# A change to a kernel

A Trainium2 kernel in raw Bass. Each change is traced through the code before it is run; then its result is given, and at the end why.

## The inputs

From the reference program:

~~~python
kernel_name = 'mk_decoder_preln_d2_seqx_r4_38a69a'
~~~

The reference program's inputs, by name, type and shape:

~~~text
x: float32 [8, 256, 256]
ctx_768: float32 [8, 256, 192]
L0_attn_Wq: float32 [4, 256, 256]
L0_attn_bq: float32 [4, 256]
L0_attn_Wk: float32 [4, 256, 256]
L0_attn_bk: float32 [4, 256]
L0_attn_Wv: float32 [4, 256, 256]
L0_attn_bv: float32 [4, 256]
L0_attn_Wo: float32 [4, 256, 256]
L0_attn_bo: float32 [4, 256]
L0_attn_W1: float32 [4, 256, 1024]
L0_attn_b1: float32 [4, 1024]
L0_attn_W2: float32 [4, 1024, 256]
L0_attn_b2: float32 [4, 256]
L0_attn_g1: float32 [4, 256]
L0_attn_be1: float32 [4, 256]
L0_attn_g2: float32 [4, 256]
L0_attn_be2: float32 [4, 256]
L0_attn_gf: float32 [256]
L0_attn_bef: float32 [256]
L0_xattn_Wv: float32 [128, 256]
L0_xattn_bv: float32 [128]
L0_xattn_Wt: float32 [128, 192]
L0_xattn_bt: float32 [128]
L0_ffn_gate_w: float32 [256, 8]
L0_ffn_w0: float32 [256, 256]
L0_ffn_b0: float32 [256]
L0_ffn_w1: float32 [256, 256]
L0_ffn_b1: float32 [256]
L1_attn_in_proj_w: float32 [1024, 256]
L1_attn_in_proj_b: float32 [1024]
L1_attn_conv_w: float32 [512, 1, 4]
L1_attn_conv_b: float32 [512]
L1_attn_x_proj_w: float32 [96, 512]
L1_attn_dt_proj_w: float32 [512, 64]
L1_attn_dt_proj_b: float32 [512]
L1_attn_out_proj_w: float32 [256, 512]
L1_attn_out_proj_b: float32 [256]
L1_attn_A_log: float32 [512, 16]
L1_attn_D: float32 [512]
L1_xattn_Wq: float32 [256, 512]
L1_xattn_Wk: float32 [192, 512]
L1_xattn_Wv: float32 [192, 512]
L1_xattn_Wo: float32 [512, 256]
L1_xattn_bo: float32 [256]
L1_ffn_Wr: float32 [256, 8]
L1_ffn_br: float32 [8]
L1_ffn_W1: float32 [8, 256, 1024]
L1_ffn_b1: float32 [8, 1024]
L1_ffn_W2: float32 [8, 1024, 256]
L1_ffn_b2: float32 [8, 256]
~~~

## The kernel

This version passes the check below. Parts that the changes do not touch are left out, as marked.

~~~python
import numpy as np
import concourse.bass as bass
from concourse import mybir
from contextlib import ExitStack
F32 = mybir.dt.float32
BF16 = mybir.dt.bfloat16
I32 = mybir.dt.int32
ALU = mybir.AluOpType
ACT = mybir.ActivationFunctionType
AX = mybir.AxisListType.X
P = 128
B, S, D = 8, 256, 256
N = B * S
NT = N // P
KC = D // P
PAIRS = B // 2
TT = 4
W = TT * P
L, H, HD, FF = 4, 16, 16, 1024
# ... lines 20 to 23 left out
HX, CT, E0 = 128, 192, 8
DI, NS, DTR, KCONV = 512, 16, 64, 4
PARTS, BC = 3, 2 * NS
IC = DI // P
NG = 2
UNITS = NS // NG * IC
QH, QD = 8, 64
QI = QH * QD
# ... lines 32 to 50 stand in the diff
    c[:, C_ID:C_ID + P] = np.eye(P)
    c[:, C_TRI:C_TRI + P] = i[None, :] >= i[:, None]
    c[:, C_STRICT:C_STRICT + P] = i[None, :] > i[:, None]
# ... lines 54 to 59 stand in the diff
    c[:, C_ROW:C_ROW + BC] = (i % BC)[:, None] == np.arange(BC)[None, :]
    return c
class Steps:
    def __init__(self, eng, sem):
        self.eng, self.sem, self.base, self.n = eng, sem, 0, 0
# ... lines 65 to 70 left out
    def at(self, done):
        self.base, self.n = self.start + done, 0
# ... lines 73 to 75 left out
    def mark(self, ins):
        self.n += 1
        ins.then_inc(self.sem, 1)
        return self.base + self.n
    def passed(self, count):
        self.eng.wait_ge(self.sem, count)
    def after(self, ins):
        self.passed(self.mark(ins))
    def apart(self, ins):
        self.n += 1
        ins.then_inc(self.sem, 1)
        hold(self.eng, self.sem, self.base + self.n)
def hold(eng, sem, value):
    eng.wait_ge(sem, value)
    eng.sem_inc(HELD[0], 1)
HELD = [None]
def attention_and_ffn(eng, body):
    body(0, (0, 0), None)
    with eng.Fori(0, L - 1) as l:
        with eng.Fori(0, PAIRS - 1) as p:
# ... lines 96 to 103 stand in the diff
        body(q + 1, q)
    body(None, PAIRS - 1)
class Arena:
    def __init__(self, tile, at):
        self.tile, self.at, self.top = tile, at, at
# ... lines 109 to 117 left out
def decoder(nc, t, out):
    ctx = ExitStack()
    def sem(name):
        return ctx.enter_context(nc.semaphore(name))
    ts = bass.ts
# ... lines 123 to 125 left out
    xst = keep(NT, D)
    hst = keep(NT, D)
    const = keep(C_ALL)
# ... lines 129 to 131 left out
    strict, ones = const[:, C_STRICT:C_STRICT + P], const[:, C_ONES:C_ONES + P]
    mhalf, slot0 = const[:, C_MHALF:C_MHALF + TT], const[:, C_SLOT:C_SLOT + 8]
    head_mask = const[:, C_BD:C_BD + KC * P]
    bc_parts = ctx.enter_context(nc.sbuf_tensor("bc_parts", [PARTS * BC, W], BF16))
# ... lines 136 to 159 left out
    w_sv, w_st = a(KC, HX), a(2, HX)
# ... lines 161 to 166 left out
    conv_b, dt_b, skip = cols[:, 26:30], cols[:, 30:34], cols[:, 34:38]
    rows2 = a(4 * D + 2 * D + NE)
    r_gf, r_bef, r_out, r_xo = (rows2[:, i * D:(i + 1) * D] for i in range(4))
# ... lines 170 to 174 left out
    xc, xn, xnT = a(TT, D), a(TT, D), a(KC, W)
    ctxT = a(2, W)
    STAGE = a.at
    vT, tT, vsq, tsq, tn, vn, dn = a(W), a(W), a(W), a(W), a(W), a(TT), a(TT, D)
# ... lines 179 to 182 left out
    zs, xs, dt, dtx = a(IC, W), a(IC, W), a(IC, W), a(IC, W)
    dtr, bc = a(W, rows=DTR), a(W, rows=PARTS * BC)
# ... lines 185 to 187 left out
    dA, uh = [a(NG, W) for _ in range(2)], [a(NG, W) for _ in range(2)]
# ... lines 189 to 192 left out
    soft_e, soft_l, soft_d, soft_r = chunks_at(units_at), chunks_at(units_at + IC * W), dtx, chunks_at(late + 2 * NG * W)
    xr, xrT = uh[0].rearrange("p n (t d) -> p (n t) d", d=D), dA[0]
# ... lines 195 to 201 left out
    picked, before, rank = a(NT, NE), a(NT, NE), a(NT, NE)
# ... lines 203 to 214 left out
    pa = [ctx.enter_context(nc.psum_tensor(f"pa{i}", [P, 512], F32)) for i in range(4)]
# ... lines 216 to 218 left out
    const_in, x_in = sem("const_in"), [sem(f"x_in{p}") for p in range(PAIRS)]
# ... lines 220 to 222 left out
    var_ready, rstd_ready = sem("var_ready"), sem("rstd_ready")
    h_ready, hbuf_ready, xb_ready = sem("h_ready"), sem("hbuf_ready"), sem("xb_ready")
# ... lines 225 to 237 left out
    w_in_2, ctx_in, a_exp, a_ready = sem("w_in_2"), sem("ctx_in"), sem("a_exp"), sem("a_ready")
    xn_ready, xc_ready, x_kept, xf_kept = sem("xn_ready"), sem("xc_ready"), sem("x_kept"), sem("xf_kept")
    tr2_done, tr2_out = sem("tr2_done"), sem("tr2_out")
    vt_done, vt_ready, nrm_done, nrm_ready, dots_done = (sem(n) for n in ("vt_done", "vt_ready", "nrm_done", "nrm_ready", "dots_done"))
    gate_done, gl_ready, ge_ready, pair_done, eb_ready, sil_ready = (
        sem(n) for n in ("gate_done", "gl_ready", "ge_ready", "pair_done", "eb_ready", "sil_ready"))
    in_done, in_out, conv_ready, xs_ready, xp_done, xp_out = (
        sem(n) for n in ("in_done", "in_out", "conv_ready", "xs_ready", "xp_done", "xp_out"))
    dtp_done, soft_ready, dt_ready, bc_done, bc_out = (sem(n) for n in ("dtp_done", "soft_ready", "dt_ready", "bc_done", "bc_out"))
    da_ready, scan_done, hc_ready, ysum_done, yg_ready, proj_done = (
        sem(n) for n in ("da_ready", "scan_done", "hc_ready", "ysum_done", "yg_ready", "proj_done"))
    qkv_done, qkv_out, s2_done, nm_ready, pexp_ready = (sem(n) for n in ("qkv_done", "qkv_out", "s2_done", "nm_ready", "pexp_ready"))
    pT_done, pT_out, av2_done, at2_ready, wo2_done = (sem(n) for n in ("pT_done", "pT_out", "av2_done", "at2_ready", "wo2_done"))
    route_done, wo2_out = sem("route_done"), sem("wo2_out")
    lost_ready, start_ready = sem("lost_ready"), sem("start_ready")
# ... lines 253 to 259 stand in the diff
    we_in, xg_in, down3_done, ye_ready, ye_kept = ([sem(f"{n}{j}") for j in range(2)] for n in ("we_in", "xg_in", "down3_done", "ye_ready", "ye_kept"))
    back_in, final_ready = [sem(f"back_in{p}") for p in range(PAIRS)], sem("final_ready")
    HELD[0] = sem("held")
# ... lines 263 to 269 stand in the diff
    def two(tile, s):
        return tile[:, 2 * s:2 * s + 2, :]
    block = ctx.enter_context(nc.Block())
    @block.sync
    def _(sp):
        sp.dma_start(const, t["consts"]).then_inc(const_in, 16)
        for p in range(PAIRS):
            sp.dma_start(xst[:, TT * p:TT * p + TT, :],
                         t["x"][p * W:(p + 1) * W, :].rearrange("(t p) d -> p t d", p=P)).then_inc(x_in[p], 16)
        def layer_weights(l, first):
            def after(sem, per_pair):
                if not first:
                    sp.wait_ge(sem, l * PAIRS * per_pair)
# ... lines 283 to 299 left out
            if not first:
                sp.wait_ge(h_ready, 2 * PAIRS + 2 * l * PAIRS)
# ... lines 302 to 306 left out
        for dst, name in ((w_sv, "sim_wv"), (w_gate, "gate"), (w_pair, "pair_w"), (w_in, "ssm_in"), (w_xp, "ssm_xp"),
                          (w_out, "ssm_out"), (w_r, "L1_ffn_Wr")):
            sp.dma_start(dst, t[name].rearrange("(k p) n -> p k n", p=P)).then_inc(w_in_2, 16)
        sp.dma_start(w_st[:, 0, :], t["sim_wt"][0:P, :]).then_inc(w_in_2, 16)
        sp.dma_start(w_st[0:CT - P, 1, :], t["sim_wt"][P:CT, :]).then_inc(w_in_2, 16)
        for dst, name in ((w_dt, "ssm_dt"), (cols, "cols"), (acol, "a_log")):
            sp.dma_start(dst, t[name]).then_inc(w_in_2, 16)
# ... lines 314 to 329 left out
        sp.wait_ge(logits_ready, PAIRS)
# ... lines 331 to 349 left out
        for p in range(PAIRS):
            sp.wait_ge(final_ready, TT * p + TT)
            sp.dma_start(out[p * W:(p + 1) * W, :].rearrange("(t p) d -> p t d", p=P), xst[:, TT * p:TT * p + TT, :]).then_inc(out_done, 16)
        sp.wait_ge(out_done, 16 * PAIRS)
    @block.gpsimd
    def _(pool):
        step = Steps(pool, pool_step)
        def deviations(n, c, k):
            hold(pool, var_ready, n)
            step.apart(nc.gpsimd.tensor_scalar(ve[:, c:c + k], mv[:, c:c + k, 1], LN_EPS, None, ALU.add))
            nc.gpsimd.tensor_tensor(rstd[:, c:c + k], ve[:, c:c + k], mhalf[:, 0:k], ALU.pow).then_inc(rstd_ready, 1)
        nc.gpsimd.memset(zero, 0.0).then_inc(zero_ready, 1)
        hold(pool, const_in, 16)
        step.enter()
        deviations(1, 0, TT)
        pool.wait_ge(h_ready, 2)
        nc.gpsimd.tensor_copy(hbuf, hst[:, 0:TT, :]).then_inc(hbuf_ready, 1)
        with pool.Fori(1, PAIRS) as p:
            step.at(p)
# ... lines 369 to 375 stand in the diff
            if attn and ffn:
                hold(pool, h_ready, 2 * n + 2)
# ... lines 378 to 387 stand in the diff
                    hold(pool, r1_ready, 2 * m + 2)
                nc.gpsimd.tensor_tensor(xb, hst[:, ts(p, TT), :], row(V_BO, TT), ALU.add).then_inc(xb_ready, 1)
            if ffn:
                hold(pool, ln2_in, 16 * lf + 16)
                for s in range(2):
# ... lines 393 to 417 stand in the diff
                                                    ALU.mult).then_inc(u_ready, 1)
                    deviations(GROUPS + groups + k + 1, 0, TT)
# ... lines 420 to 426 stand in the diff
        pool.wait_ge(zeroed, 16 * 4)
        pool.wait_ge(places_ready, 1)
        pool.wait_ge(xf_kept, PAIRS + 1)
        for i in range(NT):
            for k in range(2):
                nc.gpsimd.indirect_dma_start(
                    out=rows_to, out_offset=bass.IndirectOffsetOnAxis(ap=into[k][:, i:i + 1], axis=0), in_=hst[:, i, :], in_offset=None,
# ... lines 434 to 440 left out
        for i in range(NT):
            for k in range(2):
                nc.gpsimd.indirect_dma_start(
                    out=back[:, 2 * i + k, :], out_offset=None, in_=rows_back,
                    in_offset=bass.IndirectOffsetOnAxis(ap=outof[k][:, i:i + 1], axis=0),
# ... lines 446 to 452 stand in the diff
                nc.scalar.copy(dst, src).then_inc(tr_out, 1)
            if attn:
                for k in range(KC):
                    evacuate(k, hT[:, k, :], pt[k][:, :])
                for j in range(2 * KC):
                    act.wait_ge(min_ready, 4 * n + j + 1)
                    nc.scalar.activation(expq[:, j, :], expq[:, j, :], ACT.Exp).then_inc(exp_ready, 1)
            if ffn:
                for s in range(2):
                    act.wait_ge(ytr_done, 2 * m + s + 1)
                    nc.scalar.copy(yT[:, :, s * S:(s + 1) * S], pt[s][:, :].rearrange("p (k t) -> p k t", k=KC)).then_inc(ytr_out, 1)
                act.wait_ge(w1_in, 32 * ffn[0] + 32)
            for half in range(2):
                if ffn:
                    for i in range(FM // 2 * half, FM // 2 * (half + 1)):
                        act.wait_ge(up_done, FM * m + i + 1)
                        nc.scalar.activation(gT[:, i, :], pa[i % 4][:, :], ACT.Gelu, bias=b1[:, i:i + 1]).then_inc(gelu_ready, 1)
                if attn and half == 0:
                    for s in range(2):
                        evacuate(2 + s, ktok[:, s, :], pt[s][:, 0:D])
            def weighed(tile):
                act.wait_ge(av_done, 4 * n + tile + 1)
                nc.scalar.copy(num[tile % 2], po[tile % 2][:, :].rearrange("p (b q) -> p b q", b=H // HB)).then_inc(num_out, 1)
            def attention_evacuated(s):
                evacuate(4 + s, attT[:, :, s * S:(s + 1) * S], pt[s][:, :].rearrange("p (k t) -> p k t", k=KC))
            if not ffn:
                act.wait_ge(zeroed, 16 * 4)
            if attn:
                weighed(0)
                weighed(1)
                act.wait_ge(numT_done, 4 * n + 1)
                weighed(2)
                act.wait_ge(numT_done, 4 * n + 2)
                weighed(3)
                attention_evacuated(0)
                attention_evacuated(1)
        attention_and_ffn(act, layer)
        a_ = nc.scalar.activation
        step = Steps(act, act_step)
        act.wait_ge(w_in_2, W2_IN)
        a_(acol, acol, ACT.Exp).then_inc(a_exp, 1)
        step.enter()
        def mixer(p, q):
            def input_transposed(k):
                for s in range(2):
                    act.wait_ge(tr2_done, TR2 * p + k + s + 1)
                    nc.scalar.copy(xnT[:, :, s * S:(s + 1) * S], pt[s][:, :].rearrange("p (k t) -> p k t", k=KC)).then_inc(tr2_out, 1)
            def row_copied(g, k):
                act.wait_ge(bc_done, 32 * p + 2 * NG * g + k + 1)
                if k == 0 and g >= 2:
                    act.wait_ge(hc_ready, UNITS * p + IC * (g - 1))
# ... lines 504 to 516 stand in the diff
                    bank = (pt[r % 2], pa[2 + r % 2], pa[r % 4])[r // 4]
                    nc.scalar.copy((kT, vv, qT)[r // 4][:, r % 4, :], bank[:, :]).then_inc(qkv_out, 1)
            def cross(i):
# ... lines 520 to 535 left out
                if i % 8 == 3 and i >= 11:
                    act.wait_ge(at2T_done, 4 * q + (i - 11) // 8 + 1)
# ... lines 538 to 551 stand in the diff
                for i in range(TT):
                    act.wait_ge(eb_ready, TT * p + i + 1)
                    a_(eb[:, i, :], eb[:, i, :], ACT.Silu).then_inc(sil_ready, 1)
                input_transposed(4)
                if q is not None:
                    act.wait_ge(xf_kept, q + 1)
                for m in range(2 * IC):
                    act.wait_ge(in_done, 8 * p + m + 1)
                    if m < IC:
                        a_(xpad[:, m, :, 3:3 + S], pa[m % 4][:, :].rearrange("p (s t) -> p s t", s=2), ACT.Identity,
                           bias=in_b[:, m:m + 1]).then_inc(in_out, 1)
                    else:
                        a_(zs[:, m - IC, :], pa[m % 4][:, :], ACT.Silu, bias=in_b[:, m:m + 1]).then_inc(in_out, 1)
                for c in range(IC):
                    act.wait_ge(conv_ready, IC * p + c + 1)
                    a_(xs[:, c, :], xs[:, c, :], ACT.Silu).then_inc(xs_ready, 1)
                act.wait_ge(xp_done, 2 * p + 2)
                nc.scalar.copy(dtr, pa[0][0:DTR, :]).then_inc(xp_out, 1)
# ... lines 570 to 587 stand in the diff
                if p is not None and i == UNITS + 2:
                    projected(0, 4)
                if p is not None and i < UNITS:
                    decay(i)
                j = i - 1
                if p is not None and 0 <= j < UNITS - IC:
# ... lines 594 to 600 left out
            if q is not None:
                for s in range(2):
                    act.wait_ge(xrT_done, 2 * q + s + 1)
                    nc.scalar.copy(xrT[:, :, s * S:(s + 1) * S], pt[s][:, :].rearrange("p (k t) -> p k t", k=KC)).then_inc(xrT_out, 1)
        ssm_and_cross(act, mixer)
        act.wait_ge(lt_ready, 1)
        a_(gexp, gexp, ACT.Exp).then_inc(gexp_ready, 1)
        with act.Fori(0, NE // 2) as q:
            for j in range(2):
                for s in range(2):
                    act.wait_ge(tr3_done, 4 * q + 2 * j + s + 1)
                    nc.scalar.copy(xgT[:, :, s * S:(s + 1) * S], pt[s][:, :].rearrange("p (k t) -> p k t", k=KC)).then_inc(tr3_out, 1)
                act.wait_ge(we_in[j], 64 * q + 64)
                for m in range(EF // P):
                    act.wait_ge(up3_done, 16 * q + 8 * j + m + 1)
                    a_(gTe[:, m, :], pa[m % 4][:, :], ACT.Gelu, bias=b1e[j][:, m:m + 1]).then_inc(gelu3_ready, 1)
    @block.vector
    def _(dve):
        step = Steps(dve, dve_step)
        v = nc.vector
        def normalise(n, c, src, dst):
            for i, one in enumerate(src):
                last = v.bn_stats(out=stats[:, c + i, :], in_=one)
            step.apart(last)
            for i in range(len(src)):
                last = v.bn_aggr(out=mv[:, c + i, :], in_=stats[:, c + i, :])
            last.then_inc(var_ready, 1)
            dve.wait_ge(rstd_ready, n)
            for i, one in enumerate(src):
                last = v.tensor_scalar(dst[i], one, mv[:, c + i, 0:1], rstd[:, c + i:c + i + 1], ALU.subtract, ALU.mult)
            return last
# ... lines 632 to 635 left out
        def first_rows(p):
            step.at(p)
            at = [bass.ds(p * TT + i, 1) for i in range(TT)]
            normalise(p + 1, 0, [xst[:, j, :].rearrange("p a d -> p (a d)") for j in at],
                      [hst[:, j, :].rearrange("p a d -> p (a d)") for j in at]).then_inc(h_ready, 2)
        dve.wait_ge(x_in[0], 16)
        first_rows(0)
        for p in range(1, PAIRS):
            dve.wait_ge(x_in[p], 16)
        with dve.Fori(1, PAIRS) as p:
# ... lines 646 to 654 stand in the diff
                step.apart(last)
                for i in (2 * s, 2 * s + 1):
# ... lines 657 to 663 stand in the diff
                step.after(v.tensor_tensor(two(dst, s), two(dst, s), row(gamma, 2), ALU.mult))
            if ffn:
                lf, pf = ffn
                dve.wait_ge(xb_ready, m + 1)
                dve.wait_ge(h_ready, 2 * PAIRS + 2 * m)
# ... lines 669 to 676 left out
                for s in range(2):
                    scaled(s, s, r1, y, V_G1)
                    v.tensor_tensor(two(y, s), two(y, s), row(V_BE1, 2), ALU.add).then_inc(y_ready, 1)
            if attn:
# ... lines 681 to 692 left out
                v.tensor_scalar(kE, kf, const[:, C_EVEN:C_EVEN + 1], None, ALU.mult).then_inc(keo_ready, 1)
                v.tensor_scalar(kO, kf, const[:, C_ODD:C_ODD + 1], None, ALU.mult).then_inc(keo_ready, 1)
# ... lines 695 to 706 left out
            def mask_scores(tile):
                if tile >= 2:
                    dve.wait_ge(av_done, 4 * n + tile - 1)
                for g in range(4):
                    i = 4 * tile + g
                    dve.wait_ge(sc_done, 16 * n + i + 1)
                    v.tensor_tensor(scm[:, i % 8, :, :], pa[g][:, :].rearrange("p (h q) -> p h q", h=4),
                                    tri.unsqueeze(1).broadcast_to([P, 4, P]), ALU.mult).then_inc(scm_ready, 1)
            def divide(tile):
# ... lines 716 to 719 left out
                v.tensor_tensor(att[:, tile, :].rearrange("p (h e) -> p h e", h=H), num[:, :, 0:HD],
                                den[:, tile, :].unsqueeze(2).broadcast_to([P, H, HD]), ALU.mult).then_inc(att_ready, 1)
            def ffn_residual(s):
                dve.wait_ge(down_done, 2 * m + s + 1)
                dve.wait_ge(yb_ready, 2 * m + s + 1)
                v.tensor_tensor(two(r1, s), po[s][:, :].rearrange("p (t d) -> p t d", t=2), two(yb, s), ALU.add).then_inc(down_out, 1)
                dve.wait_ge(down_out, 2 * m + s + 1)
                statistics(s, r1)
            def ffn_normalised(s):
                scaled(2 + s, s, r1, r1, V_G2)
                v.tensor_tensor(hst[:, bass.ds(pf * TT + 2 * s, 2), :], two(r1, s), row(V_BE2, 2), ALU.add).then_inc(h_ready, 1)
# ... lines 731 to 743 left out
            if attn:
                mask_scores(3)
                divide(1)
            if ffn:
                ffn_normalised(1)
# ... lines 749 to 757 stand in the diff
        v.tensor_copy(row_of_bc[:, :], const[0:PARTS * BC, C_ROW:C_ROW + BC]).then_inc(sel_row_ready, 1)
        v.tensor_scalar(acol, acol, -1.0, None, ALU.mult).then_inc(a_ready, 1)
        dve.wait_ge(a_ready, 1)
        step.enter()
        def mixer(p, q):
            step.at((SSM_STEPS * p if p is not None else SSM_STEPS * PAIRS) + (CROSS_STEPS * q if q is not None else 0))
# ... lines 764 to 772 stand in the diff
                    dve.wait_ge(s2_done, 16 * q + u + 1)
                    step.after(v.tensor_reduce(mx[:, u % 4, :], bank_score[:, :].rearrange("p (b j) -> p b j", b=2), AX, ALU.max))
                    v.tensor_scalar(nm[:, u % 4, :], mx[:, u % 4, :], -SCALE, None, ALU.mult).then_inc(nm_ready, 1)
                if i % 8 == 0 and i >= 8:
# ... lines 777 to 779 left out
                    v.tensor_tensor(at2.rearrange("p (h d) -> p h d", h=QH), bank_av[:, :].rearrange("p (h d) -> p h d", h=QH),
                                    sm[:, tile, :].unsqueeze(2).broadcast_to([P, QH, QD]), ALU.mult).then_inc(at2_ready, 1)
                if i % 8 == 3 and i >= 11:
# ... lines 783 to 785 left out
                    if tile == 0:
                        dve.wait_ge(x_kept, q + 2)
                    v.tensor_tensor(row_of, bank_score[:, 0:D], row_of, ALU.add).then_inc(wo2_out, 1)
            def unit(i):
                g, c = i // IC, i % IC
# ... lines 791 to 801 stand in the diff
                if c == 0:
# ... lines 803 to 827 stand in the diff
                step.after(v.tensor_reduce(gmax, gates, AX, ALU.max))
                v.tensor_tensor(lg, gates, gmax.unsqueeze(2).broadcast_to([P, TT, E0]), ALU.subtract).then_inc(gl_ready, 1)
# ... lines 830 to 850 left out
                for tap in range(KCONV):
                    for c in range(IC):
                        if tap == 0:
                            dve.wait_ge(in_out, 8 * p + c + 1)
                        at = KCONV - 1 - tap
# ... lines 856 to 866 left out
                step.after(v.tensor_tensor(bc, pt[1][0:PARTS * BC, :], bc_parts[:, :], ALU.subtract))
                for k in range(1, PARTS):
# ... lines 869 to 891 stand in the diff
                elif i:
                    cross(i - 1)
            if q is not None:
                cross(UNITS - 1)
            if p is not None:
                for c in range(IC):
                    dve.wait_ge(ysum_done, UNITS * p + UNITS - IC + c + 1)
                    step.after(v.scalar_tensor_tensor(dtx[:, c, :], xs[:, c, :], skip[:, c:c + 1], pa[c][:, :], ALU.mult, ALU.add))
                    v.tensor_tensor(dtx[:, c, :], dtx[:, c, :], zs[:, c, :], ALU.mult).then_inc(yg_ready, 1)
            if q is not None:
                cross(UNITS)
            if p is not None:
                for s in range(2):
                    dve.wait_ge(proj_done, 2 * p + s + 1)
                    step.after(v.tensor_tensor(two(xc, s), pa[s][:, :].rearrange("p (t d) -> p t d", t=2), two(xc, s), ALU.add))
                v.tensor_tensor(xc, xc, wide(r_out, TT), ALU.add).then_inc(xc_ready, 1)
                dve.wait_ge(xc_ready, p + 1)
                normalised(4)
            if q is not None:
                cross(UNITS + 3)
# ... lines 912 to 918 stand in the diff
            assert step.n == (SSM_STEPS if p is not None else 0) + (CROSS_STEPS if q is not None else 0), step.n
        ssm_and_cross(dve, mixer)
        step.at(PAIRS * (SSM_STEPS + CROSS_STEPS))
        def each(row):
            return row.unsqueeze(2).broadcast_to([P, NT, NE])
        dve.wait_ge(logits_ready, PAIRS)
# ... lines 925 to 936 left out
        v.tensor_tensor(gexp, lt[1], lt[0], ALU.subtract).then_inc(lt_ready, 1)
# ... lines 938 to 958 left out
        def experts_out(q, first):
            for j in range(2):
# ... lines 961 to 963 left out
                for s in range(2):
                    dve.wait_ge(down3_done[j], 2 * q + s + 1)
                    v.tensor_tensor(two(ye[j], s), po[s][:, :].rearrange("p (t d) -> p t d", t=2),
                                    b2e[j].unsqueeze(1).broadcast_to([P, 2, D]), ALU.add).then_inc(ye_ready[j], 1)
# ... lines 968 to 970 left out
        dve.wait_ge(x_kept, PAIRS + 1)
        for i in range(NT):
            if i % TT == 0:
                dve.wait_ge(back_in[i // TT], 16 * 2 * TT)
            step.after(v.scalar_tensor_tensor(xst[:, i, :], back[:, 2 * i, :], gate[0][:, i:i + 1], xst[:, i, :], ALU.mult, ALU.add))
            v.scalar_tensor_tensor(xst[:, i, :], back[:, 2 * i + 1, :], gate[1][:, i:i + 1], xst[:, i, :], ALU.mult, ALU.add).then_inc(final_ready, 1)
    @block.tensor
    def _(pe):
        mm = nc.tensor.matmul
# ... lines 980 to 986 stand in the diff
                    for g in range(4):
# ... lines 988 to 991 left out
                        last = mm(pa[g][:, ts(e, P)], keys, qf[ts(g, 32), c, ts(tile, P)], start=True, stop=True)
                        if e == 3:
                            last.then_inc(sc_done, 1)
            def weigh(tile):
# ... lines 996 to 1000 left out
                for b in range(H // HB):
                    c, half = b // 2, b % 2
# ... lines 1003 to 1131 left out
        def mixer(p, q):
            def input_transposed(k, n):
                pe.wait_ge(xn_ready, XN * p + n)
                for s in range(2):
                    if k:
                        pe.wait_ge(tr2_out, TR2 * p + k + s - 1)
                    for c in range(KC):
                        for i in range(2):
                            last = transposed(pt[s][:, ts(2 * c + i, P)], xn[:, 2 * s + i, ts(c, P)])
                    last.then_inc(tr2_done, 1)
                pe.wait_ge(tr2_out, TR2 * p + k + 2)
# ... lines 1143 to 1183 left out
            def projections(first, end):
                for r in range(first, end):
                    m = r % 4
                    bank = (pt[r % 2], pa[2 + r % 2], pa[m])[r // 4][:, :]
                    if r in (2, 3, 6, 7):
                        pe.wait_ge(qkv_out, 12 * p + r - 1)
                    if r >= 10:
                        pe.wait_ge(qkv_out, 12 * p + 8)
                    if r < 4:
                        mm(bank, w_k[:, 0, ts(m, P)], ctxT[:, 0, :], start=True, stop=False)
                        last = mm(bank, w_k[0:CT - P, 1, ts(m, P)], ctxT[0:CT - P, 1, :], start=False, stop=True)
                    elif r < 8:
                        mm(bank, ctxT[:, 0, ts(m, P)], w_v[:, 0, :], start=True, stop=False)
                        last = mm(bank, ctxT[0:CT - P, 1, ts(m, P)], w_v[0:CT - P, 1, :], start=False, stop=True)
                    else:
                        for c in range(KC):
                            last = mm(bank, w_q[:, c, ts(m, P)], xnT[:, c, :], start=c == 0, stop=c == KC - 1)
                    last.then_inc(qkv_done, 1)
# ... lines 1202 to 1204 left out
            def cross(i):
# ... lines 1206 to 1216 left out
                if i % 8 == 3 and i >= 11:
                    tile = i // 8 - 1
                    pe.wait_ge(at2T_out, 4 * q + tile + 1)
                    pe.wait_ge(pexp_ready, 16 * q + min(4 * tile + 6, 16))
                    for c in range(QC):
# ... lines 1222 to 1240 stand in the diff
                    last.then_inc(dots_done, 1)
                input_transposed(2, 2)
                for i in range(TT):
                    for c in range(KC):
                        last = mm(pa[0][:, ts(i, E0)], xnT[:, c, ts(i, P)], w_gate[:, c, :], start=c == 0, stop=c == KC - 1)
# ... lines 1246 to 1262 left out
                for c in range(IC):
                    last = mm(pt[1][0:PARTS * BC, :], w_xp[:, c, DTR:], xs[:, c, :], start=c == 0, stop=c == IC - 1)
                last.then_inc(xp_done, 1)
                pe.wait_ge(xp_out, 2 * p + 2)
                for c in range(IC):
                    mm(pa[c][:, :], w_dt[:, ts(c, P)], dtr, start=True, stop=True).then_inc(dtp_done, 1)
                pe.wait_ge(bc_split, p + 1)
# ... lines 1270 to 1276 stand in the diff
                j = i + 1
                if p is not None and j < UNITS - IC:
                    row_spread(j // IC + 1, j % IC)
                if q is not None:
                    cross_scores(i)
                if p is not None and i:
                    state_sum(i - 1)
                if q is not None:
# ... lines 1285 to 1297 stand in the diff
            if q is not None:
                pe.wait_ge(wo2_out, 4 * q + 4)
            if p is not None:
                projections(4, 8)
                pe.wait_ge(qkv_out, 12 * p + 4)
                input_transposed(6, 4)
                projections(8, 12)
            if q is not None:
                pe.wait_ge(xr_ready, q + 1)
# ... lines 1307 to 1324 left out
        mm(pa[1][:, 0:NT * NE], ones, flat_sel, start=True, stop=True).then_inc(rank_done, 1)
# ... lines 1326 to 1401 left out
~~~

## The check

Each version is built for the chip and then run in the instruction-level simulator with its race detector on. The run must end, and the outputs must be finite and agree with the reference within bounds. A version can fail by a data race, a semaphore race, a deadlock, NaN or inf, wrong values, a read of memory that it has not written, or a refusal by the build. The simulator fills memory that was never written with NaN and refuses most reads of bytes that still belong to an earlier tile.

## Change 1, to the kernel above

~~~diff
--- before.py
+++ after.py
@@ -32,19 +32,22 @@
 QC = QI // P
 NE, EF, CAP = 8, 1024, N * 2 // 8
 SIM_EPS = 1e-8
-DECAY_TOP = 1.0 - 2.0 ** -24
-DECAY_HALF = -2.0 ** -16
+NORM_MIN = 1e-30
+DECAY_TOP = 1.0 - 2.0 ** -15
+DECAY_MID = DECAY_TOP + 2.0 ** -16 - 2.0 ** -24
 DECAY_GRID = 384.0
 SCALE = QD ** -0.5
 ATTN_STEPS, FFN_STEPS = 9, 12
-SSM_STEPS, CROSS_STEPS = 113, 22
-ACT_STEPS = 2
+END_STEPS = 5
+SSM_STEPS, CROSS_STEPS = 81, 22
+ACT_STEPS = UNITS
 CROSS_SLOTS = 36
 C_ID, C_TRI, C_STRICT, C_ONES, C_BD = 0, 128, 256, 384, 512
 C_EVEN = C_BD + KC * P
 C_ODD, C_MHALF, C_SLOT = C_EVEN + 1, C_EVEN + 2, C_EVEN + 6
 C_ROW = C_SLOT + 8
-C_ALL = C_ROW + BC
+C_MID = C_ROW + BC
+C_ALL = C_MID + 1
 def shape_constants():
     c = np.zeros((P, C_ALL), np.float32)
     i = np.arange(P)
@@ -54,6 +57,7 @@
     c[:, C_ONES:C_ONES + P] = 1.0
     c[:, C_BD:C_BD + KC * P] = (i // HD)[:, None] == (np.arange(KC * P) // VA)[None, :]
     c[:, C_EVEN] = (i // HD) % 2 == 0
+    c[:, C_MID] = DECAY_MID
     c[:, C_ODD] = (i // HD) % 2 == 1
     c[:, C_MHALF:C_MHALF + 4] = -0.5
     c[:, C_SLOT:C_SLOT + 8] = 512.0 * np.arange(8)
@@ -96,8 +100,8 @@
             body(l * PAIRS + p + 1, (l, p + 1), (l, p))
         body(l * PAIRS + PAIRS, (l + 1, 0), (l, PAIRS - 1))
     with eng.Fori(0, PAIRS - 1) as p:
-        body((L - 1) * PAIRS + p + 1, (L - 1, p + 1), (L - 1, p))
-    body(L * PAIRS, None, (L - 1, PAIRS - 1))
+        body((L - 1) * PAIRS + p + 1, (L - 1, p + 1), (L - 1, p), p)
+    body(L * PAIRS, None, (L - 1, PAIRS - 1), PAIRS - 1)
 def ssm_and_cross(eng, body):
     body(0, None)
     with eng.Fori(0, PAIRS - 1) as q:
@@ -253,7 +257,7 @@
     u_ready, dtx_ready, bc_split, sel_row_ready = sem("u_ready"), sem("dtx_ready"), sem("bc_split"), sem("sel_row_ready")
     at2T_done, at2T_out = sem("at2T_done"), sem("at2T_out")
     xr_ready, xrT_done, xrT_out = sem("xr_ready"), sem("xrT_done"), sem("xrT_out")
-    soft_e_ready, soft_u_ready = sem("soft_e_ready"), sem("soft_u_ready")
+    soft_e_ready, soft_u_ready, abs_ready, relu_ready = sem("soft_e_ready"), sem("soft_u_ready"), sem("abs_ready"), sem("relu_ready")
     logits_ready, sel_ready, rank_done, lt_ready, gexp_ready, places_ready = (
         sem(n) for n in ("logits_ready", "sel_ready", "rank_done", "lt_ready", "gexp_ready", "places_ready"))
     scattered, tr3_done, tr3_out, up3_done, gelu3_ready = (sem(n) for n in ("scattered", "tr3_done", "tr3_out", "up3_done", "gelu3_ready"))
@@ -263,7 +267,7 @@
     V_BV, V_BO, V_G1, V_BE1, V_B2, V_G2, V_BE2 = range(7)
     LAYERS_DONE = 2 * PAIRS * (L + 1)
     W2_IN, CROSS_W_IN = 16 * 13, 16 * 6
-    GROUPS = PAIRS + 4 * L * PAIRS
+    GROUPS = PAIRS + 4 * L * PAIRS + PAIRS
     TR2, XN = 8, 4
     def row(i, n):
         return vecs[:, i, :].unsqueeze(1).broadcast_to([P, n, D])
@@ -369,7 +373,7 @@
             deviations(p + 1, 0, TT)
         step.at(PAIRS)
         step.enter()
-        def layer(n, attn, ffn):
+        def layer(n, attn, ffn, end=None):
             m = n - 1
             if attn:
                 la, p = attn
@@ -378,10 +382,11 @@
                 hold(pool, tr_done, 6 * m + 2)
                 nc.gpsimd.tensor_copy(hbuf, hst[:, ts(p, TT), :]).then_inc(hbuf_ready, 1)
             if ffn:
-                step.at(m * 4)
+                groups = 4 * m if end is None else 4 * m + end
+                step.at(groups)
                 lf = ffn[0]
                 for s in range(2):
-                    deviations(PAIRS + 4 * m + s + 1, 2 * s, 2)
+                    deviations(PAIRS + groups + s + 1, 2 * s, 2)
             if attn:
                 hold(pool, bvo_in, 16 * la + 16)
                 if ffn:
@@ -393,25 +398,28 @@
                     hold(pool, y_ready, 2 * m + s + 1)
                     nc.gpsimd.tensor_tensor(two(yb, s), two(y, s), row(V_B2, 2), ALU.add).then_inc(yb_ready, 1)
                 for s in range(2):
-                    deviations(PAIRS + 4 * m + 2 + s + 1, 2 * s, 2)
+                    deviations(PAIRS + groups + 2 + s + 1, 2 * s, 2)
+                if end is not None:
+                    deviations(PAIRS + groups + 5, 0, TT)
         attention_and_ffn(pool, layer)
-        step.at(L * PAIRS * 4)
+        step.at(L * PAIRS * 4 + PAIRS)
         pool.sem_inc(x_kept, 1)
         pool.sem_inc(xf_kept, 1)
         step.enter()
         def mixer(p, q):
-            groups = 0 if q is None else 6 * q + 5
+            groups = 0 if q is None else 5 * q + 4
             step.at(groups)
             if p is not None:
-                for k in range(5):
-                    if k == 4:
-                        hold(pool, dtx_ready, p + 1)
+                for k in range(4):
+                    if k == 3:
                         for i in range(UNITS):
                             g, c = i // IC, i % IC
                             hold(pool, da_ready, UNITS * p + i + 1)
-                            nc.gpsimd.memset(dA[i % 2].rearrange("p n (s t) -> p (n s) t", s=2)[:, :, 0], 0.0).then_inc(start_ready, 1)
+                            nc.gpsimd.memset(dA[i % 2].rearrange("p n (s t) -> p (n s) t", s=2)[:, :, 0], DECAY_TOP).then_inc(start_ready, 1)
                             if i >= len(uh):
                                 hold(pool, ysum_done, UNITS * p + i - len(uh) + 1)
+                            if i in (0, 2):
+                                hold(pool, dtx_ready, 2 * p + 1 + i // 2)
                             if c == 0:
                                 hold(pool, bc_out, 32 * p + 2 * NG * (g + 1))
                             nc.gpsimd.tensor_tensor(uh[i % len(uh)], dtx[:, c, :].unsqueeze(1).broadcast_to([P, NG, W]), Bs[g % 2],
@@ -420,7 +428,7 @@
                 hold(pool, xc_ready, p + 1)
                 nc.gpsimd.tensor_copy(xst[:, ts(p, TT), :], xc).then_inc(x_kept, 1)
             if q is not None:
-                deviations(GROUPS + groups + (6 if p is not None else 1), 0, TT)
+                deviations(GROUPS + groups + (5 if p is not None else 1), 0, TT)
                 hold(pool, xr_ready, q + 1)
                 nc.gpsimd.tensor_copy(hst[:, ts(q, TT), :], xr).then_inc(xf_kept, 1)
         ssm_and_cross(pool, mixer)
@@ -446,7 +454,7 @@
                     bounds_check=NE * CAP - 1, oob_is_err=False).then_inc(back_in[i // TT], 16)
     @block.scalar
     def _(act):
-        def layer(n, attn, ffn):
+        def layer(n, attn, ffn, end=None):
             m = n - 1
             def evacuate(k, dst, src):
                 act.wait_ge(tr_done, 6 * n + k + 1)
@@ -504,13 +512,14 @@
                 nc.scalar.copy((Bs, Cs)[k % 2][g % 2][:, k // 2, :], bank_row[:, :]).then_inc(bc_out, 1)
             def decay(i):
                 g, c = i // IC, i % IC
-                if i < 2:
-                    act.wait_ge(dt_ready, 2 * p + 2)
-                else:
+                if i < IC:
+                    act.wait_ge(dt_ready, 2 * p + 1 + i // 2)
+                if i >= 2:
                     act.wait_ge(scan_done, UNITS * p + i - 1)
                 for n in range(NG):
                     last = a_(dA[i % 2][:, n, :], dt[:, c, :], ACT.Exp, scale=acol[:, c, NG * g + n:NG * g + n + 1])
-                last.then_inc(da_ready, 1)
+                step.after(last)
+                a_(dA[i % 2], dA[i % 2], ACT.Relu, scale=-1.0, bias=const[:, C_MID:C_MID + 1]).then_inc(da_ready, 1)
             def projected(first, end):
                 for r in range(first, end):
                     act.wait_ge(qkv_done, 12 * p + r + 1)
@@ -538,14 +547,14 @@
                     nc.scalar.copy(at2T, bank_tr[:, :].rearrange("p (k t) -> p k t", k=QC)).then_inc(at2T_out, 1)
             if p is not None:
                 step.at(ACT_STEPS * p)
-                input_transposed(0)
-                for i, (full, square) in enumerate(((vT, vsq), (tT, tsq))):
-                    act.wait_ge(vt_done, 2 * p + i + 1)
+                for k, (i, full, square, norm, of) in enumerate(((1, tT, tsq, tn, pa[3][:, :]), (0, vT, vsq, vn, pa[2][:, 0:TT]))):
+                    if k:
+                        input_transposed(0)
+                    act.wait_ge(vt_done, 2 * p + k + 1)
                     a_(full, pa[i][:, :], ACT.Identity, bias=sim_b[:, i:i + 1]).then_inc(vt_ready, 1)
                     a_(square, pa[i][:, :], ACT.Square, bias=sim_b[:, i:i + 1]).then_inc(vt_ready, 1)
-                act.wait_ge(nrm_done, p + 1)
-                a_(vn, pa[2][:, 0:TT], ACT.Sqrt).then_inc(nrm_ready, 1)
-                a_(tn, pa[3][:, :], ACT.Sqrt).then_inc(nrm_ready, 1)
+                    act.wait_ge(nrm_done, 2 * p + k + 1)
+                    a_(norm, of, ACT.Sqrt).then_inc(nrm_ready, 1)
                 input_transposed(2)
                 act.wait_ge(gl_ready, p + 1)
                 a_(lg, lg, ACT.Exp).then_inc(ge_ready, 1)
@@ -570,18 +579,14 @@
                 nc.scalar.copy(bc_parts[:, :], pt[1][0:PARTS * BC, :]).then_inc(xp_out, 1)
                 for c in range(IC):
                     act.wait_ge(dtp_done, IC * p + c + 1)
-                    a_(soft_e[:, c, :], pa[c][:, :], ACT.Abs, bias=dt_b[:, c:c + 1])
-                    last = a_(dt[:, c, :], pa[c][:, :], ACT.Relu, bias=dt_b[:, c:c + 1])
-                step.after(last)
+                    a_(soft_e[:, c, :], pa[c][:, :], ACT.Abs, bias=dt_b[:, c:c + 1]).then_inc(abs_ready, 1)
+                act.wait_ge(abs_ready, IC * p + IC)
                 halves = [slice(0, IC // 2), slice(IC // 2, IC)]
                 for half in halves:
                     a_(soft_e[:, half], soft_e[:, half], ACT.Exp, scale=-1.0).then_inc(soft_e_ready, 1)
                 for k, half in enumerate(halves):
                     act.wait_ge(soft_u_ready, 2 * p + k + 1)
-                    last = a_(soft_l[:, half], soft_d[:, half], ACT.Ln)
-                step.after(last)
-                for half in halves:
-                    a_(soft_r[:, half], soft_l[:, half], ACT.Exp, scale=-1.0).then_inc(soft_ready, 1)
+                    a_(soft_l[:, half], soft_d[:, half], ACT.Ln).then_inc(soft_ready, 1)
                 for k in range(2 * NG):
                     row_copied(0, k)
             for i in range(CROSS_SLOTS):
@@ -646,9 +651,10 @@
             first_rows(p)
         step.at(PAIRS)
         step.enter()
-        def layer(n, attn, ffn):
+        def layer(n, attn, ffn, end=None):
             m = n - 1
-            step.at(n * ATTN_STEPS + m * FFN_STEPS if ffn else 0)
+            ended = 0 if end is None else end
+            step.at(n * ATTN_STEPS + m * FFN_STEPS + ended * END_STEPS if ffn else 0)
             def statistics(s, rows):
                 for i in (2 * s, 2 * s + 1):
                     last = v.bn_stats(out=stats[:, i, :], in_=rows[:, i, :])
@@ -657,7 +663,7 @@
                     last = v.bn_aggr(out=mv[:, i, :], in_=stats[:, i, :])
                 last.then_inc(var_ready, 1)
             def scaled(group, s, rows, dst, gamma):
-                dve.wait_ge(rstd_ready, PAIRS + 4 * m + group + 1)
+                dve.wait_ge(rstd_ready, PAIRS + 4 * m + ended + group + 1)
                 for i in (2 * s, 2 * s + 1):
                     last = v.tensor_scalar(dst[:, i, :], rows[:, i, :], mv[:, i, 0:1], rstd[:, i:i + 1], ALU.subtract, ALU.mult)
                 step.after(last)
@@ -749,9 +755,18 @@
             if attn:
                 divide(2)
                 divide(3)
-            assert step.n == (ATTN_STEPS if attn else 0) + (FFN_STEPS if ffn else 0)
+            if end is not None:
+                dve.wait_ge(w_in_2, W2_IN)
+                hold(dve, h_ready, 2 * PAIRS + 2 * m + 2)
+                rows_of = [hst[:, bass.ds(end * TT + i, 1), :].rearrange("p a d -> p (a d)") for i in range(TT)]
+                pair = hst[:, ts(end, TT), :]
+                step.after(normalise(PAIRS + 4 * m + ended + 5, 0, rows_of, rows_of))
+                for gain, op in ((r_gf, ALU.mult), (r_bef, ALU.add)):
+                    step.after(v.tensor_tensor(pair, pair, gain.unsqueeze(1).broadcast_to([P, TT, D]), op))
+                step.after(v.tensor_tensor(xst[:, ts(end, TT), :], xst[:, ts(end, TT), :], pair, ALU.add))
+            assert step.n == (ATTN_STEPS if attn else 0) + (FFN_STEPS if ffn else 0) + (END_STEPS if end is not None else 0)
         attention_and_ffn(dve, layer)
-        step.at(L * PAIRS * (ATTN_STEPS + FFN_STEPS))
+        step.at(L * PAIRS * (ATTN_STEPS + FFN_STEPS) + PAIRS * END_STEPS)
         dve.wait_ge(w_in_2, W2_IN)
         dve.wait_ge(a_exp, 1)
         dve.wait_ge(h_ready, LAYERS_DONE)
@@ -764,9 +779,9 @@
             xct, xnt = [xc[:, i, :] for i in range(TT)], [xn[:, i, :] for i in range(TT)]
             def wide(r, n):
                 return r.unsqueeze(1).broadcast_to([P, n, r.shape[1]])
-            groups = GROUPS + (0 if q is None else 6 * q + 5)
+            groups = GROUPS + (0 if q is None else 5 * q + 4)
             def normalised(k):
-                normalise(groups + k + 1, 0, xct, xnt).then_inc(xn_ready, 1)
+                normalise(groups + k, 0, xct, xnt).then_inc(xn_ready, 1)
             def cross(i):
                 if i % 2 == 0 and i // 2 < 16:
                     u = i // 2
@@ -791,11 +806,10 @@
                 decay, h = dA[i % 2], uh[i % len(uh)]
                 flat = "p n t -> p (n t)"
                 dve.wait_ge(start_ready, UNITS * p + i + 1)
-                floored = step.mark(v.tensor_scalar(decay, decay, DECAY_TOP, DECAY_HALF, ALU.min, ALU.add))
+                floored = step.mark(v.tensor_scalar(decay, decay, DECAY_GRID, DECAY_GRID + DECAY_TOP, ALU.add, ALU.subtract))
                 if q is not None and i:
                     cross(i - 1)
                 step.passed(floored)
-                step.after(v.tensor_scalar(decay, decay, DECAY_GRID, DECAY_GRID, ALU.add, ALU.subtract))
                 dve.wait_ge(u_ready, UNITS * p + i + 1)
                 v.tensor_tensor_scan(h.rearrange(flat), decay.rearrange(flat), h.rearrange(flat), 0.0, ALU.mult, ALU.add).then_inc(scan_done, 1)
                 dve.wait_ge(scan_done, UNITS * p + i + 1)
@@ -803,25 +817,23 @@
                     dve.wait_ge(bc_out, 32 * p + 2 * NG * (g + 1))
                 v.tensor_tensor(h, h, Cs[g % 2], ALU.mult).then_inc(hc_ready, 1)
             if p is not None:
-                hold(dve, x_kept, p + 1)
-                at = [bass.ds(p * TT + i, 1) for i in range(TT)]
-                step.after(normalise(groups + 1, 0, [hst[:, j, :].rearrange("p a d -> p (a d)") for j in at], xct))
-                step.after(v.tensor_tensor(xc, xc, wide(r_gf, TT), ALU.mult))
-                step.after(v.tensor_tensor(xc, xc, wide(r_bef, TT), ALU.add))
-                step.after(v.tensor_tensor(xc, xc, xst[:, ts(p, TT), :], ALU.add))
                 if q is not None:
-                    dve.wait_ge(tr2_done, TR2 * p)
-                normalised(1)
-                dve.wait_ge(nrm_ready, 2 * p + 2)
+                    hold(dve, tr2_done, TR2 * p)
+                rows_of = [xst[:, bass.ds(p * TT + i, 1), :].rearrange("p a d -> p (a d)") for i in range(TT)]
+                normalise(groups + 1, 0, rows_of, xnt).then_inc(xn_ready, 1)
+                for k, norm in enumerate((tn, vn)):
+                    dve.wait_ge(nrm_ready, 2 * p + k + 1)
+                    step.after(v.tensor_scalar(norm, norm, NORM_MIN, None, ALU.max))
+                    step.after(v.reciprocal(norm, norm))
                 for i in range(TT):
-                    last = v.tensor_scalar(dn[:, i, :], tn[:, (i // 2) * S:(i // 2 + 1) * S], vn[:, i:i + 1], SIM_EPS, ALU.mult, ALU.max)
+                    last = v.tensor_scalar(dn[:, i, :], tn[:, (i // 2) * S:(i // 2 + 1) * S], vn[:, i:i + 1], 1.0 / SIM_EPS, ALU.mult, ALU.min)
                 step.after(last)
-                step.after(v.reciprocal(dn, dn))
                 for s in range(2):
                     dve.wait_ge(dots_done, 2 * p + s + 1)
                     last = v.tensor_tensor(two(dn, s), po[s][:, :].rearrange("p (t d) -> p t d", t=2), two(dn, s), ALU.mult)
                 step.after(last)
-                step.after(v.tensor_tensor(xc, xc, dn, ALU.add))
+                hold(dve, x_kept, p + 1)
+                step.after(v.tensor_tensor(xc, xst[:, ts(p, TT), :], dn, ALU.add))
                 normalised(2)
                 dve.wait_ge(gate_done, p + 1)
                 gates = pa[0][:, 0:TT * E0].rearrange("p (t e) -> p t e", t=TT)
@@ -869,23 +881,32 @@
                     last = v.tensor_copy(bc_parts[ts(k, BC), :], bc[ts(k, BC), :])
                 step.after(last)
                 step.after(v.tensor_tensor(bc[ts(2, BC), :], bc[ts(2, BC), :], bc_parts[ts(2, BC), :], ALU.subtract))
-                v.tensor_copy(bc_parts[ts(2, BC), :], bc[ts(2, BC), :]).then_inc(bc_split, 1)
+                step.after(v.tensor_copy(bc_parts[ts(2, BC), :], bc[ts(2, BC), :]))
+                odd = bc_parts[:, :].rearrange("r (t two) -> r t two", two=2)[:, :, 1]
+                v.tensor_scalar(odd, odd, -1.0, None, ALU.mult).then_inc(bc_split, 1)
+                for c in range(IC):
+                    dve.wait_ge(abs_ready, IC * p + c + 1)
+                    v.tensor_scalar(dt[:, c, :], pa[c][:, :], dt_b[:, c:c + 1], 0.0, ALU.add, ALU.max).then_inc(relu_ready, 1)
                 halves = [slice(0, IC // 2), slice(IC // 2, IC)]
                 for k, half in enumerate(halves):
                     dve.wait_ge(soft_e_ready, 2 * p + k + 1)
                     v.tensor_scalar(soft_d[:, half], soft_e[:, half], 1.0, None, ALU.add).then_inc(soft_u_ready, 1)
+                dve.wait_ge(relu_ready, IC * p + IC)
+                v.tensor_scalar(soft_r, soft_e, 0.5, -1.0, ALU.mult, ALU.add)
+                dve.wait_ge(soft_u_ready, 2 * p + 2)
+                step.after(v.scalar_tensor_tensor(soft_e, soft_d, 1.0, soft_e, ALU.subtract, ALU.subtract))
+                step.after(v.tensor_tensor(soft_e, soft_e, soft_r, ALU.mult))
+                step.after(v.tensor_tensor(dt, dt, soft_e, ALU.add))
+                masked = []
                 for k, half in enumerate(halves):
-                    dve.wait_ge(soft_u_ready, 2 * p + k + 1)
-                    v.scalar_tensor_tensor(soft_e[:, half], soft_d[:, half], 1.0, soft_e[:, half], ALU.subtract, ALU.subtract).then_inc(lost_ready, 1)
+                    dve.wait_ge(soft_ready, 2 * p + k + 1)
+                    masked.append(step.mark(v.scalar_tensor_tensor(soft_l[:, half], soft_d[:, half], 1.0, soft_l[:, half], ALU.is_gt, ALU.mult)))
                 for k, half in enumerate(halves):
-                    dve.wait_ge(lost_ready, 2 * p + k + 1)
-                    dve.wait_ge(soft_ready, 2 * p + k + 1)
-                    v.scalar_tensor_tensor(soft_l[:, half], soft_d[:, half], 1.0, soft_l[:, half], ALU.is_gt, ALU.mult)
-                    step.after(v.scalar_tensor_tensor(soft_e[:, half], soft_e[:, half], -1.0, soft_r[:, half], ALU.mult, ALU.mult))
-                    step.after(v.tensor_tensor(soft_l[:, half], soft_l[:, half], soft_e[:, half], ALU.add))
+                    step.passed(masked[k])
                     v.tensor_tensor(dt[:, half], dt[:, half], soft_l[:, half], ALU.add).then_inc(dt_ready, 1)
-                dve.wait_ge(dt_ready, 2 * p + 2)
-                v.tensor_tensor(dtx, dt, xs, ALU.mult).then_inc(dtx_ready, 1)
+                for k, half in enumerate(halves):
+                    dve.wait_ge(dt_ready, 2 * p + k + 1)
+                    v.tensor_tensor(dtx[:, half], dt[:, half], xs[:, half], ALU.mult).then_inc(dtx_ready, 1)
             for i in range(UNITS):
                 if p is not None:
                     unit(i)
@@ -912,7 +933,7 @@
                 dve.wait_ge(wo2_out, 4 * q + 4)
                 rows_of = [xst[:, bass.ds(q * TT + i, 1), :].rearrange("p a d -> p (a d)") for i in range(TT)]
                 step.apart(v.tensor_tensor(xst[:, ts(q, TT), :], xst[:, ts(q, TT), :], wide(r_xo, TT), ALU.add))
-                normalise(groups + (6 if p is not None else 1), 0, rows_of, [xr[:, i, :] for i in range(TT)]).then_inc(xr_ready, 1)
+                normalise(groups + (5 if p is not None else 1), 0, rows_of, [xr[:, i, :] for i in range(TT)]).then_inc(xr_ready, 1)
                 dve.wait_ge(route_done, q + 1)
                 v.tensor_tensor(lgall[:, ts(q, TT), :], po[0][:, 0:TT * NE].rearrange("p (t e) -> p t e", t=TT), wide(r_r, TT), ALU.add)\
                     .then_inc(logits_ready, 1)
@@ -980,7 +1001,7 @@
         def transposed(dst, src):
             return nc.tensor.transpose(dst, src, ident)
         pe.wait_ge(const_in, 16)
-        def layer(n, attn, ffn):
+        def layer(n, attn, ffn, end=None):
             m = n - 1
             def scores(tile):
                 for e in range(4):
@@ -1222,19 +1243,21 @@
                         last = mm(bank_score[:, 0:D], at2T[:, c, :], w_o[:, c, :], start=c == 0, stop=c == QC - 1)
                     last.then_inc(wo2_done, 1)
             if p is not None:
-                input_transposed(0, 1)
                 if q is not None:
                     pe.wait_ge(qkv_out, 12 * p)
+                pe.wait_ge(ctx_in, 32 * p + 32)
+                mm(pa[1][:, :], w_st[:, 0, :], ctxT[:, 0, :], start=True, stop=False)
+                mm(pa[1][:, :], w_st[0:CT - P, 1, :], ctxT[0:CT - P, 1, :], start=False, stop=True).then_inc(vt_done, 1)
+                pe.wait_ge(vt_ready, 4 * p + 2)
+                mm(pa[3][:, :], ones, tsq, start=True, stop=True).then_inc(nrm_done, 1)
+                input_transposed(0, 1)
                 for c in range(KC):
                     last = mm(pa[0][:, :], w_sv[:, c, :], xnT[:, c, :], start=c == 0, stop=c == KC - 1)
                 last.then_inc(vt_done, 1)
-                pe.wait_ge(ctx_in, 32 * p + 32)
-                mm(pa[1][:, :], w_st[:, 0, :], ctxT[:, 0, :], start=True, stop=False)
-                mm(pa[1][:, :], w_st[0:CT - P, 1, :], ctxT[0:CT - P, 1, :], start=False, stop=True).then_inc(vt_done, 1)
                 pe.wait_ge(vt_ready, 4 * p + 4)
                 for i in range(TT):
-                    mm(pa[2][:, i:i + 1], vsq[:, ts(i, P)], ones[:, 0:1], start=True, stop=True)
-                mm(pa[3][:, :], ones, tsq, start=True, stop=True).then_inc(nrm_done, 1)
+                    last = mm(pa[2][:, i:i + 1], vsq[:, ts(i, P)], ones[:, 0:1], start=True, stop=True)
+                last.then_inc(nrm_done, 1)
                 for s in range(2):
                     for i in range(2):
                         last = mm(po[s][:, ts(i, S)], vT[:, ts(2 * s + i, P)], tT[:, s * S:(s + 1) * S], start=True, stop=True)
@@ -1270,7 +1293,8 @@
                 pe.wait_ge(sel_row_ready, 1)
                 for k in range(2 * NG):
                     row_spread(0, k)
-                pe.wait_ge(soft_ready, 2 * p + 2)
+                pe.wait_ge(soft_e_ready, 2 * p + 2)
+                pe.wait_ge(relu_ready, IC * p + IC)
             if p is not None:
                 row_spread(1, 0)
             for i in range(UNITS + 1):
@@ -1285,13 +1309,14 @@
                     cross(i)
             if p is not None:
                 pe.wait_ge(w_cross_in, CROSS_W_IN)
-                projections(0, 4)
+                projections(0, 2)
                 pe.wait_ge(yg_ready, IC * p + IC)
                 for s in range(2):
                     for i in range(2):
                         for c in range(IC):
                             last = mm(pa[s][:, ts(i, D)], dtx[:, c, ts(2 * s + i, P)], w_out[:, c, :], start=c == 0, stop=c == IC - 1)
                     last.then_inc(proj_done, 1)
+                projections(2, 4)
             if q is not None:
                 for i in range(UNITS + 1, CROSS_SLOTS):
                     cross(i)
~~~

### Trace

1. The hunks, in diff order.
   - Constants: `NORM_MIN`, new `DECAY_TOP`, `DECAY_MID`, `END_STEPS`, `SSM_STEPS` 81, `ACT_STEPS = UNITS`, and column `C_MID`.
   - `attention_and_ffn` passes a fourth argument in the last layer.
   - Semaphores `abs_ready` and `relu_ready`. `GROUPS` grows by `PAIRS`.
   - Pool: `layer` gets an `end` deviation, `mixer` has 4 groups instead of 5, the memset value changes, and `dtx_ready` is counted by halves.
   - ACT: `decay` adds a Relu, the norm stage is reordered, and softplus is trimmed.
   - DVE: an end block on `hst`/`xst`, one floor operation per unit, reciprocal norms, a sign flip of odd `bc_parts` columns, and relu from `pa[c]`.
   - PE: the context matmul moves first, the waits before the row spread change, and projections split into (0,2) and (2,4).

2. Is every `layer` able to take the new argument? Pool, scalar, vector and tensor each define `end=None`. Closed.

3. Group counts in the layers. Pool uses `groups = 4*m + end`. The body for pair 0 of the last layer has m=12, end=0, so its deviations are PAIRS+49..52 and then PAIRS+53. Pair 1 has m=13, end=1, groups=53, so it starts at PAIRS+54. The last body has m=15, end=3 and ends at PAIRS+68. `GROUPS` = 4+64+4 = 72, which matches. DVE waits `PAIRS + 4*m + ended + group + 1` and `+5`, the same numbers.

4. Group counts in the mixer. Pool does four deviations for p, then a fifth for q. The first body ends at 4, and (q+1,q) starts at 5q+4. The final body has q=3, groups=19, and waits for 20. DVE uses `groups + 1`, then `normalised(2..4)` as groups+k, then +5. The units sit before the deviation k=3, which is `normalised(4)`. The counts agree; the call for 3 is left out but unchanged.

5. DVE steps. The end block has one `apart` in `normalise`, one after it, two for the gains and one for `xst`, so 5.
   - Mixer, per unit: two steps become one, with UNITS = 16/2*4 = 32, so minus 32.
   - Opening: formerly 5+1+4 = 10, now 1+4+1+1+1 = 8.
   - Softplus: formerly 4, now 3+2, and the bc copy adds 1.
   - Net: 113-32-2+2 = 81, equal to the constant. ACT has 32 `after` calls per p, matching `ACT_STEPS`.

6. Does the end block harm other readers of `hst`? `hold(dve, h_ready, 2*PAIRS+2*m+2)` equals 8 plus two per finished pair. The pair `end` was read for attention one body earlier, and `xb_ready` at m+1 covers Pool's read. The current attention reads pair p+1. Its `mv` and `rstd` reuse is ordered by `var_ready` and `rstd_ready`.

7. Could `dve.wait_ge(w_in_2, W2_IN)` inside the end block deadlock? Most of the SP loads are printed, but the lines just before and after them are left out. If they waited for all of `h_ready` (40), pair 0's end block would hang. The printed `dve.wait_ge(h_ready, LAYERS_DONE)` follows the `w_in_2` wait separately, which suggests the load does not imply the layers' end. The printed waits show no cycle; some risk stays.

8. Decay arithmetic. ACT writes relu(MID - e). DVE adds 384, where fp32 spacing is 2^-15, and subtracts 384+TOP, which lies on that grid. The result is minus the floored decay. The memset to TOP gives TOP+384-(384+TOP) = 0, so each sequence restarts. A negated decay needs alternating signs: odd columns of `bc_parts` are negated for both B and C rows. With S=256 even, the parity restarts properly, and the product of C and state regains its sign. The values hold.

9. ACT ordering in `decay`: `step.after(last)` waits for the second Exp, and the first is earlier on a FIFO queue. Relu then reads both. The bias column `C_MID` is filled in `shape_constants`.

10. Do Abs on ACT and relu on DVE collide in `pa[c]`? The Trainium skill's PSUM page says two engines on one bank and quadrant raise an error even for reads. DVE waits `abs_ready, IC*p+c+1` before `pa[c]`, so ACT has left that bank. PE waits `relu_ready, IC*p+IC` before later sums. Closed by those lines.

11. Softplus. `soft_r = 0.5e-1` approximates -1/(1+e), exact at e=0 and e=1, applied only to a rounding residue. The `step.after` wait on the overwrite of `soft_e` precedes the reading of `soft_r`. ACT's Ln only reads `soft_d`; `dtx` overwrites it after `soft_ready` and `dt_ready`.

12. Can half-counted `dt_ready` let ACT write `dA` over live soft data? `soft_e` is consumed by `dt += soft_e`, waited for before any `dt_ready`. `uh[1]` is written at i=1 after `dtx_ready` 2p+1, whose instruction follows both `dt` additions. Units 2 and 3 wait 2p+2. `soft_r` is last read before `dt_ready`, and group 1's row copies come after `decay(1)`. The exact layout is left out, though `units_at` offsets fit this.

13. Early context stage. ACT now writes `tT` before the first xn transpose. PE's `vt_done` comes after its wait for `qkv_out 12*p`, and earlier in order after `yg_ready`, so `zs` and `xs` of the previous pair are free. `pa[1]` was read by DVE before `xn_ready` of step 4, which PE also passed. Counters: `vt_ready` 4p+2 then 4p+4, and `nrm_done` 2p+1 then 2p+2. For p=0 the sequence is context, square, norm, transpose, v, norm on both PE and ACT, with no cycle. Whether phase-1 buffers are free at p=0 rests on left-out waits around `ctx_in`.

14. Split projections. ACT at slot 34 waits for `qkv_done` 12p+4, now behind `yg_ready` and the output projection. DVE reaches `yg_ready` after `cross(31)`, which needs nothing of ACT beyond slot 34. ACT's at2T copy at slot 35 comes later. r=2 waits `qkv_out` 12p+1, supplied by ACT's r=0 copy. No cycle.

15. Reciprocal norms: the maximum with 1e-30 keeps them finite, and the minimum with 1/eps preserves the bound.

16. Weighing: all printed counts, signs and orders close. The riskiest new access is DVE's read of `pa[c]` beside ACT's, closed by `abs_ready`. The residual doubt is the `w_in_2` wait inside the layers and the overlap of unprinted buffers. The forecast is a pass.

Verdict before the run: it passes the check (chance of passing: 75 in 100).

### Result

The version passed the check.

## Why change 1 passed

A near version failed with a data race:

~~~text
PsumBankConflict: PSUM bank conflict (core 0): DVE READ(pa0) and the earlier Activation READ(pa0) both use PSUM bank 0, partitions 0-31, and nothing orders them: the earlier instruction is Activation instruction #417 and engine DVE is only synchronized with Activation instructions through #416.
Prior Instruction I-1901 : ACT Activation wait:S[dtp_done]>=1 out=[dt.float32@arena_set+30679:[[52800, 128], [1, 512]]] in=[dt.float32@pa0_set:[[512, 128], [1, 512]], dt.float32@arena_set+51184:[[52800, 128], [1, 1]], 1, 0] func=ActivationFunctionType.Abs 
[cut]
~~~

From that version to this one:

~~~diff
--- before.py
+++ after.py
@@ -41,5 +41,5 @@
 END_STEPS = 5
 SSM_STEPS, CROSS_STEPS = 81, 22
-ACT_STEPS = 1 + UNITS
+ACT_STEPS = UNITS
 CROSS_SLOTS = 36
 C_ID, C_TRI, C_STRICT, C_ONES, C_BD = 0, 128, 256, 384, 512
@@ -258,5 +258,5 @@
     at2T_done, at2T_out = sem("at2T_done"), sem("at2T_out")
     xr_ready, xrT_done, xrT_out = sem("xr_ready"), sem("xrT_done"), sem("xrT_out")
-    soft_e_ready, soft_u_ready, relu_ready = sem("soft_e_ready"), sem("soft_u_ready"), sem("relu_ready")
+    soft_e_ready, soft_u_ready, abs_ready, relu_ready = sem("soft_e_ready"), sem("soft_u_ready"), sem("abs_ready"), sem("relu_ready")
     logits_ready, sel_ready, rank_done, lt_ready, gexp_ready, places_ready = (
         sem(n) for n in ("logits_ready", "sel_ready", "rank_done", "lt_ready", "gexp_ready", "places_ready"))
@@ -580,6 +580,6 @@
                 for c in range(IC):
                     act.wait_ge(dtp_done, IC * p + c + 1)
-                    last = a_(soft_e[:, c, :], pa[c][:, :], ACT.Abs, bias=dt_b[:, c:c + 1])
-                step.after(last)
+                    a_(soft_e[:, c, :], pa[c][:, :], ACT.Abs, bias=dt_b[:, c:c + 1]).then_inc(abs_ready, 1)
+                act.wait_ge(abs_ready, IC * p + IC)
                 halves = [slice(0, IC // 2), slice(IC // 2, IC)]
                 for half in halves:
@@ -886,5 +886,5 @@
                 v.tensor_scalar(odd, odd, -1.0, None, ALU.mult).then_inc(bc_split, 1)
                 for c in range(IC):
-                    dve.wait_ge(dtp_done, IC * p + c + 1)
+                    dve.wait_ge(abs_ready, IC * p + c + 1)
                     v.tensor_scalar(dt[:, c, :], pa[c][:, :], dt_b[:, c:c + 1], 0.0, ALU.add, ALU.max).then_inc(relu_ready, 1)
                 halves = [slice(0, IC // 2), slice(IC // 2, IC)]
~~~

The weakest place is the softplus start, where two engines read the same accumulator bank. PE fills `pa[c]` and increments `dtp_done`. ACT then reads the bank with `ACT.Abs`, and DVE reads it with `ALU.add, ALU.max` into `dt`. Neither read changes data, yet the Trainium skill's PSUM page counts reads by two engines of one bank and quadrant as a collision.

The near version gave both readers the same wait, `dtp_done`, with count `IC * p + c + 1`. That count orders each reader behind PE but not behind the other. Its `step.after(last)` held only ACT. The message names exactly this: DVE READ(pa0) against Activation READ(pa0), the Abs waiting on `S[dtp_done]>=1`, with DVE synchronised only through #416 while the Abs is #417.

In this version each Abs carries `.then_inc(abs_ready, 1)`, and DVE does `dve.wait_ge(abs_ready, IC * p + c + 1)` before it reads `pa[c]`. One increment per chunk and a matching count put ACT out of bank c first. `act.wait_ge(abs_ready, IC * p + IC)` also takes over the wait for all four Abs writes of `soft_e` before the Exp reads them. PE waits on `relu_ready`, `IC * p + IC`, after `row_spread(0, k)` and before the unit loop, whose state sums write `pa[c]` again. The deciding rule is in the message and on the skill page; the run on a chip is not run.

The trace in hindsight. The forecast was right. Step 10 decided it: it asked whether the two reads of `pa[c]` meet, cited the same-bank rule for reads, and closed on `abs_ready`, the wait whose absence failed the near version. The recounts hold: `GROUPS` 72, `SSM_STEPS` 113-32-2+2 = 81, 32 ACT steps. Step 7 (the `w_in_2` wait inside the layers), step 12 (the buffer layout) and step 13 (phase-one buffers at p=0) rested partly on left-out lines. The pass settles in the simulator that the wait does not hang and that no buffer overlap raises a race.

To carry over. When a change moves one of two reads of a PSUM bank to another engine, check that something orders the second reader after the first, such as a wait on a semaphore the first reader increments, since a shared wait on the matmul orders neither reader against the other.
